# A change to a kernel

A Trainium2 kernel in Tile. Each change is traced through the code before it is run; then its result is given, and at the end why.

## The inputs

From the reference program:

~~~python
kernel_name = 'mk_macaron_d2_jaxref_r8_8c9dd1'
~~~

The reference program's inputs, by name, type and shape:

~~~text
L0_attn_x: float32 [4, 512, 128]
L0_attn_W_qkv: float32 [128, 3072]
L0_attn_RF: float32 [16, 64, 64]
L0_attn_W_out: float32 [1024, 128]
L0_attn_b_out: float32 [128]
L0_ffn_w_gate: float32 [16, 128]
L0_ffn_w1_e: float32 [16, 64, 128]
L0_ffn_w3_e: float32 [16, 64, 128]
L0_ffn_w2_e: float32 [16, 128, 64]
L0_ffn_w1_s: float32 [128, 128]
L0_ffn_w3_s: float32 [128, 128]
L0_ffn_w2_s: float32 [128, 128]
L1_attn_w_qkv: float32 [128, 3072]
L1_attn_w_o: float32 [1024, 128]
L1_attn_log_p: float32 [16, 1, 1]
L1_attn_log_a: float32 [16, 1, 1]
L1_attn_w1: float32 [32, 32]
L1_attn_b1: float32 [32]
L1_attn_w2: float32 [32, 16]
L1_attn_b2: float32 [16]
L1_ffn_Wg: float32 [128, 512]
L1_ffn_bg: float32 [512]
L1_ffn_Wu: float32 [128, 512]
L1_ffn_bu: float32 [512]
L1_ffn_Wd: float32 [512, 128]
L1_ffn_bd: float32 [128]
L1_ffn_Wq: float32 [128, 512]
L1_ffn_keys: float32 [4, 64, 2, 64]
L1_ffn_down_embed: float32 [512, 128]
L1_ffn_up_embed: float32 [512, 128]
~~~

## The kernel

This version passes the check below. Parts that the changes do not touch are left out, as marked.

~~~python
from contextlib import ExitStack
import numpy as np
import concourse.bass as bass
import concourse.tile as tile
from concourse import mybir
from concourse._compat import with_exitstack
from concourse.masks import make_identity
FP = mybir.dt.float32
AF = mybir.ActivationFunctionType
ALU = mybir.AluOpType
AX = mybir.AxisListType
PSUM = bass.MemoryType.PSUM
DRAM = bass.MemoryType.DRAM
P = 128
NB, SEQ, DIM = 4, 512, 128
NT = NB * SEQ // P
BT = SEQ // P
H, DH = 16, 64
NHP = H // 2
EPS_LN = 1e-5
NE, FE = 16, 64
NG = 4
NCH = NE * FE // P
PH, NK, TK, NX = 4, 64, 8, 512
NXC = NX // P
NEAR, NFAR = TK * NK, TK * TK
ALL = NEAR + NFAR
GQ = 8
XTOP = SEQ - GQ
RW = 640
KW = XTOP + P
GW = XTOP + 20
TW = XTOP + 72
ORDERED = {getattr(mybir.EngineType, e) for e in ("PE", "DVE", "Activation", "Pool")}
MASKED = -1.0e30
LOWEST = -3.0e38
TAKEN = -2.9e38
def bc(ap, axis, n):
    shape = list(ap.shape)
    shape.insert(axis, n)
    return ap.unsqueeze(axis).to_broadcast(shape)
# ... lines 42 to 47 stand in the diff
        nc = self.nc
        const = ctx.enter_context(tc.tile_pool(name="const", bufs=1, reuse_waits="tile"))
        self.const = const
        self.xs, self.pinned = [], False
        self.tokens()
        self.ident = const.tile([P, P], FP, tag="ident", name="ident")
        make_identity(nc, self.ident)
        self.nhalf = const.tile([P, BT], FP, tag="nhalf", name="nhalf")
        nc.vector.memset(self.nhalf, -0.5)
    def tokens(self):
        x_tok = self.t["x"].flatten_outer_dims()
        for i in range(NT):
# ... lines 60 to 63 left out
    def load(self, pool, name, shape, src, eng=None):
        w = pool.tile(shape, FP, tag=name, name=name)
        ins = (eng or self.nc.sync).dma_start(w, src)
        if self.pinned:
            self.tc.keep_in_program_order(ins)
        return w
# ... lines 70 to 74 left out
    def norm_T(self, blk, sb, ps, ps_tag, keep=None):
# ... lines 76 to 88 left out
    def norm_T_apply(self, blk, sb, ps, ps_tag, stats, keep=None, bufs=2):
        nc = self.nc
        mv, rs = stats
        pt = ps.tile([P, SEQ], FP, tag=ps_tag, name="ln_pt")
        for i in range(BT):
            if keep is None:
                xn = sb.tile([P, DIM], FP, tag="ln_xn", name="ln_xn")
            else:
                xn = keep[:, i, :DIM]
# ... lines 98 to 101 left out
        xT = sb.tile([P, SEQ], FP, tag="ln_xT", name="ln_xT", bufs=bufs)
        nc.scalar.copy(xT, pt)
        return xT
    def norm_stats(self, i, sb):
        nc = self.nc
        st = sb.tile([P, 6], FP, tag="lt_st", name="lt_st")
        mv = sb.tile([P, 2], FP, tag="lt_mv", name="lt_mv")
        nc.vector.bn_stats(st, self.xs[i])
        nc.vector.bn_aggr(mv, st)
        rs = sb.tile([P, 1], FP, tag="lt_rs", name="lt_rs")
        nc.gpsimd.tensor_scalar(rs, mv[:, 1:2], EPS_LN, None, ALU.add)
        nc.gpsimd.tensor_tensor(rs, rs, self.nhalf[:, 0:1], ALU.pow)
        return mv, rs
    def norm_apply(self, i, sb, stats):
        mv, rs = stats
# ... lines 117 to 126 stand in the diff
        nc = self.nc
        d = sd.tile([NE, SEQ], FP, tag="rows", name="rows")
        for a, rows in parts:
            nc.sync.dma_start(d[rows, :], a)
        w = sb.tile([P, NE // 2, SEQ], FP, tag="spread", name="spread")
        for o in range(2):
            at = d[o::2, :]
            at = bass.AP(at.tensor, at.offset, [[0, DH], *at.ap])
            nc.sync.dma_start(w[o * DH : (o + 1) * DH], at)
        return w
    def residual(self, i, psum, scale):
        self.nc.vector.scalar_tensor_tensor(self.xs[i], psum, scale, self.xs[i], ALU.mult, ALU.add)
# ... lines 139 to 147 left out
    def moe(self, between=None):
        nc, tc = self.nc, self.tc
        with (
            tc.tile_pool(name="m_sb", bufs=2, reuse_waits="tile") as sb,
            tc.tile_pool(name="m_d", bufs=2, space=DRAM) as sd,
            tc.tile_pool(name="m_ps", bufs=5, space=PSUM, reuse_waits="tile") as ps,
            tc.tile_pool(name="m_ps1", bufs=1, space=PSUM, reuse_waits="tile") as ps1,
            tc.tile_pool(name="m_po", bufs=2, space=PSUM, reuse_waits="tile") as pso,
        ):
            def gate(blk):
                xT = self.norm_T(blk, sb, ps, "mm")
                pl = ps1.tile([P, BT, NE], FP, tag="gate", name="pl")
# ... lines 160 to 209 left out
                ws = sb.tile([P, BT], FP, tag="ws", name="ws")
# ... lines 211 to 214 left out
                pc = ps1.tile([NE, SEQ], FP, tag="gate", name="pcT")
                for i in range(BT):
                    nc.tensor.transpose(pc[:, i * P : (i + 1) * P], w[:, i, :], self.ident)
                cT = sb.tile([NE, SEQ], FP, tag="cT", name="cT")
# ... lines 219 to 221 left out
                hT = sb.tile([P, NCH + 1, SEQ], FP, tag="hT", name="hT")
                for c in range(NCH + 1):
                    pg = ps.tile([P, SEQ], FP, tag="mm", name="pg")
                    nc.tensor.matmul(pg, self.w1[:, c * P : (c + 1) * P], xT, start=True, stop=True)
                    pu = ps.tile([P, SEQ], FP, tag="mm", name="pu")
# ... lines 227 to 235 left out
                    po = pso.tile([P, DIM], FP, tag="po", name="po")
# ... lines 237 to 261 left out
    def linear_fold(self, pool):
        nc, tc = self.nc, self.tc
        self.wf = wf = pool.tile([P, 2, H * DH], FP, tag="wf", name="wf")
# ... lines 265 to 268 left out
        with tc.tile_pool(name="af_ps", bufs=4, space=PSUM, reuse_waits="tile") as ps:
# ... lines 270 to 290 left out
    def linear_attn(self):
        nc, tc, wf = self.nc, self.tc, self.wf
        with (
            tc.tile_pool(name="a_w", bufs=1, reuse_waits="tile") as wp,
            tc.tile_pool(name="a_sb", bufs=2, reuse_waits="tile") as sb,
            tc.tile_pool(name="a_d", bufs=2, space=DRAM) as sd,
            tc.tile_pool(name="a_ps", bufs=5, space=PSUM, reuse_waits="tile") as ps,
            tc.tile_pool(name="a_po", bufs=3, space=PSUM, reuse_waits="tile") as pso,
# ... lines 299 to 305 left out
                xn = sb.tile([P, BT, DIM + 1], FP, tag="xn", name="xn")
# ... lines 307 to 315 left out
                        pk = ps.tile([P, SEQ], FP, tag="mm", name="pk")
# ... lines 317 to 325 left out
                    pq = ps.tile([P, SEQ], FP, tag="mm", name="pq")
# ... lines 327 to 334 left out
                    pu = pso.tile([P, n, DIM + 1], FP, tag="po", name="pu")
# ... lines 336 to 353 left out
                pd = pso.tile([P, SEQ], FP, tag="po", name="pd")
# ... lines 355 to 379 left out
                    pt = ps.tile([P, 4, P], FP, tag="mm", name="pt")
# ... lines 381 to 383 left out
                    pm = ps.tile([P, 4, DIM], FP, tag="mm", name="pm")
# ... lines 385 to 400 left out
                    py = pso.tile([P, DIM], FP, tag="po", name="py")
# ... lines 402 to 414 left out
    def peer_weights(self, pool, soon):
        t, nc = self.t, self.nc
        D = NX
        self.wg = self.load(pool, "wg", [P, D], t["Wg"])
        self.wu = self.load(pool, "wu", [P, D], t["Wu"])
        self.wd = self.load(pool, "wd", [P, D // P, DIM], t["Wd"].rearrange("(c p) o -> p c o", p=P))
        self.bg = self.load(pool, "bg", [P, D // P], t["bg"])
        self.bu = self.load(pool, "bu", [P, D // P], t["bu"])
        self.bd = self.load(pool, "bd", [P, DIM], t["bd"].partition_broadcast(P))
        nc.gpsimd.tensor_scalar(self.bd, self.bd, 0.5, None, ALU.mult)
        self.downT = self.load(pool, "downT", [P, NX], t["downT"])
        self.up = self.load(pool, "up", [P, NXC, DIM], t["up"].rearrange("(c p) o -> p c o", p=P))
        self.wsim = pool.tile([P, 2 * PH * NK], FP, tag="wsim", name="wsim")
        self.wqT = self.load(soon, "wqT", [P, PH, DIM], t["WqT"].rearrange("(c p) i -> p c i", p=P))
        self.kT = self.load(soon, "keysT", [P, PH, NK], t["keysT"])
    def peer_fold(self):
        nc, tc = self.nc, self.tc
        with tc.tile_pool(name="pf_ps", bufs=1, space=PSUM, reuse_waits="tile") as ps:
            for odd in range(2):
                r = slice(odd * NK, (odd + 1) * NK)
                pm = ps.tile([P, PH, NK], FP, tag=f"pm{odd}", name="pm")
                for k in range(PH):
                    nc.tensor.matmul(
                        pm[:, k, :], self.wqT[r, k, :], self.kT[r, k, :], start=True, stop=True
# ... lines 439 to 452 stand in the diff
                    u.stats = self.norm_T_stats(blk, sb)
                def norm(u):
                    u.xT = self.norm_T_apply(u.blk, sb, ps, "mm", u.stats, bufs=1)
                    u.hT = sb.tile([P, NXC, SEQ], FP, tag="hT", name="hT")
                    u.sP = sb.tile([P, NXC, SEQ], FP, tag="sP", name="sP")
                def quarter(u, c):
                    pq = ps.tile([P, 2 * PH * NK], FP, tag="mm", name="psim")
                    nc.tensor.matmul(
                        pq, u.xT[:, c * P : (c + 1) * P], self.wsim, start=True, stop=True
                    )
                    sim = sb.tile([P, 2, PH, NK], FP, tag="sim", name="sim", bufs=4)
                    nc.scalar.copy(sim.rearrange("p a h k -> p (a h k)"), pq)
                    u.sims.append(sim)
                    cols = slice(c * P, (c + 1) * P)
                    pg = ps.tile([P, SEQ], FP, tag="mm", name="pg")
                    nc.tensor.matmul(pg, self.wg[:, cols], u.xT, start=True, stop=True)
                    pd = ps.tile([P, SEQ], FP, tag="mm", name="pd")
                    nc.tensor.matmul(pd, self.downT[:, cols], u.xT, start=True, stop=True)
                    pu = ps.tile([P, SEQ], FP, tag="mm", name="pu")
                    nc.tensor.matmul(pu, self.wu[:, cols], u.xT, start=True, stop=True)
                    g = sb.tile([P, SEQ], FP, tag="g", name="g")
                    nc.scalar.activation(g, pg, AF.Silu, bias=self.bg[:, c : c + 1])
                    nc.scalar.activation(u.sP[:, c, :], pd, AF.Silu)
# ... lines 476 to 593 stand in the diff
                e.turn()
                d.select()
                f.norm(i - 2)
                d.heads()
                f.scores(i - 3, 0)
                e.weigh()
                e.finish()
                f.copies(i - 3, 0)
                f.turned(i - 2)
                b.take(0)
                f.scores(i - 3, 1)
                f.copies(i - 3, 1)
# ... lines 606 to 612 stand in the diff
                if 0 < blk < NB:
                    blocks[blk].quarter(part)
                f.scores(i - 3, 2)
                f.copies(i - 3, 2)
                nc.scalar.preload_act_table_set("natural_log_exp_and_others")
                b.norm8()
# ... lines 619 to 623 left out
                if part == 1 and 0 < blk + 1 < NB:
# ... lines 625 to 628 left out
    def attn_weights(self, pool, first):
# ... lines 630 to 637 left out
        for q in range(4):
            at = slice(q * H2, (q + 1) * H2)
# ... lines 640 to 686 left out
        self.near = keep.tile([4, H, TW], FP, tag="near", name="near")
        for q in range(4):
            nc.sync.dma_start(self.near[q], rows1[:, 3 - q : 3 - q + TW])
    def peer_and_scores(self, sd):
        nc, tc = self.nc, self.tc
        with (
            tc.tile_pool(name="q_1", bufs=1, reuse_waits="tile") as s1,
            tc.tile_pool(name="q_sb", bufs=2, reuse_waits="tile") as sb,
            tc.tile_pool(name="q_s", bufs=4, reuse_waits="tile") as ss,
            tc.tile_pool(name="q_ps2", bufs=2, space=PSUM, reuse_waits="tile") as ps2,
        ):
            kT = {}
            class Tile:
                def __init__(u, n):
                    u.n, (u.b, u.ib) = n, divmod(n, BT)
                    u.J = (u.ib + 1) * P
                    u.stats = self.norm_stats(n, sb)
                def norm(u):
                    u.xn = self.norm_apply(u.n, sb, u.stats)
                def turned(u, ps):
                    u.xT = self.norm_turn(u.xn, sb, ps)
# ... lines 708 to 718 left out
                        p = ps.tile([P, 2, 2, P], FP, tag="mm", name="p")
# ... lines 720 to 742 left out
                        pv = ps.tile([P, SEQ], FP, tag="mm", name="pv")
# ... lines 744 to 773 left out
            class Then:
                def __init__(u, ps):
                    u.ps = ps
                def stats(u, n):
                    if 0 <= n < NT:
                        self.tiles.append(Tile(n))
                def norm(u, n):
                    if 0 <= n < NT:
                        self.tiles[n].norm()
                def turned(u, n):
                    if 0 <= n < NT:
                        self.tiles[n].turned(u.ps)
                def rotate(u, n, s):
                    if 0 <= n < NT:
                        self.tiles[n].rotate(s, u.ps)
                def rotated(u, n, s):
                    if 0 <= n < NT:
                        self.tiles[n].rotated(s)
                def scores(u, n, t):
                    if 0 <= n < NT:
                        self.tiles[n].scores(t)
                def copies(u, n, t):
                    if 0 <= n < NT:
                        self.tiles[n].copies(t)
                def values_in(u, n):
# ... lines 799 to 811 stand in the diff
            tc.manual_schedule(engines=ORDERED),
        ):
            vs = {}
            class Pair:
                def __init__(u, unit, g0):
                    u.unit, u.t, u.g0, u.n = unit, unit.t, g0, (4, 2, 1, 1)[unit.t.ib]
                    g1 = g0 + 2 * u.n - 1
                    u.gs = [g1 - k for k in range(2 * u.n)]
                    u.q0 = unit.q0 + g1 * GQ
                    u.J = u.t.ib * P + u.q0 + GQ
# ... lines 822 to 830 stand in the diff
                            bass.AP(
                                x.tensor, x.offset, [[SEQ, 4 * H], [-4 * H * SEQ, m], [1, J]]
                            ),
                        )
# ... lines 835 to 841 stand in the diff
                    ):
                        kind = int(step > 0)
                        pitch = (SEQ, TW)[kind]
                        nc.sync.dma_start(
                            G[kind::2, :, :J],
                            bass.AP(x.tensor, x.offset, [[pitch, 4 * H], [step, m], [1, J]]),
                        )
                    u.G = [G.rearrange("p (n s) w -> p s n w", s=4)[:, s, :, :J] for s in range(4)]
                def load(u):
                    J, m = u.J, 2 * u.n
                    u.F = sf.tile([P, m, SEQ // u.n], FP, tag="F", name="F")
                    for half in range(2):
                        x = u.t.S[u.q0 + 4 * half : u.q0 + 4 * half + 4]
                        nc.sync.dma_start(
                            u.F[half::2, :, :J],
                            bass.AP(
                                x.tensor, x.offset, [[SEQ, 4 * H], [-GQ * H * SEQ, m], [1, J]]
                            ),
                        )
                def masks(u):
                    J = u.J
                    base = self.kz[:, u.off : u.off + J]
                    win = bass.AP(base.tensor, base.offset, [base.ap[0], [GQ, 2 * u.n], [1, J]])
                    nc.gpsimd.tensor_tensor(u.F[:, :, :J], u.F[:, :, :J], win, ALU.add)
                    if J < u.t.J:
                        nc.gpsimd.memset(u.F[:, :, J : u.t.J], 0.0)
                def mix1(u, busy):
                    J, n, u.busy = u.J, u.n, busy
                    ph = psh.tile([P, 4, n, SEQ // n], FP, tag="four", name="ph")
                    for x in range(4):
                        for r in range(4):
                            at = slice(32 * r, 32 * (r + 1))
                            nc.tensor.matmul(
                                ph[32 * x : 32 * (x + 1), r, :, :J],
                                self.w1s[at],
                                u.G[x ^ 1][at],
                                start=True,
# ... lines 879 to 885 stand in the diff
                        x = ht
                    nc.scalar.activation(ht, x, AF.Gelu, bias=self.b1)
                def mix2(u):
                    J = u.J
                    pf = [ps.tile([P, u.n, SEQ // u.n], FP, tag="one", name="pf") for _ in range(2)]
                    for r in range(4):
                        for c in range(2):
                            at = slice(c * DH, (c + 1) * DH)
                            nc.tensor.matmul(
                                pf[c][32 * r : 32 * (r + 1), :, :J],
                                self.w2b[at].rearrange("p h a -> p (h a)"),
                                u.ht[at, r, :, :J],
# ... lines 898 to 914 left out
                def exps(u):
                    mn, sm = u.unit.mn, u.unit.sm
                    for k, g in enumerate(u.gs):
                        F = u.F[:, k, : u.J]
                        nc.scalar.activation(
                            F,
                            F,
                            AF.Exp,
                            bias=mn[:, g : g + 1],
                            scale=-1.0,
                            accum_out=sm[:, g : g + 1],
                        )
                def turn(u):
                    nj, m = u.t.ib + 1, 2 * u.n
                    if not u.g0:
                        wT = s1.tile([P, BT * H * DH], FP, tag="wT", name="wT")
                        u.unit.wT = wT[:, : nj * H * u.unit.nq].rearrange(
                            "p (j h q) -> p j h q", j=nj, h=H
                        )
                    w, j1 = min(m, 4), 4 // min(m, 4)
                    for j0 in range(0, nj, j1):
                        js = range(j0, min(j0 + j1, nj))
                        for s0 in range(0, m, w):
                            pt = ps.tile([P, SEQ], FP, tag="one", name="pt")
                            for j in js:
                                for s in range(w):
                                    at = ((j - j0) * w + s) * P
                                    nc.tensor.transpose(
                                        pt[:, at : at + P],
                                        u.F[:, m - 1 - s0 - s, j * P : (j + 1) * P],
                                        self.ident,
                                    )
                            q = (u.g0 + s0) * GQ
                            nc.vector.tensor_copy(
                                u.unit.wT[:, js.start : js.stop, :, q : q + w * GQ].rearrange(
                                    "p j h (r q) -> p j h r q", q=2
                                ),
                                pt[:, : len(js) * w * P].rearrange(
                                    "p (j r h q) -> p j h r q", j=len(js), h=H, q=2
                                ),
                            )
            class Unit:
                def __init__(u, t, q0):
                    u.t, u.q0, u.nq = t, q0, P if t.ib < 2 else P // 2
                    u.ng = u.nq // GQ
# ... lines 960 to 966 stand in the diff
                    nc.vector.reciprocal(u.sm, u.sm)
                def norms(u):
                    pn = ps.tile([u.ng, P], FP, tag="one", name="pn")
                    nc.tensor.transpose(pn, u.sm, self.ident)
                    sT = sb.tile([u.ng, H, 2, 4], FP, tag="sT", name="sT")
                    nc.vector.tensor_copy(sT, pn.rearrange("g (r h q) -> g h q r", h=H, q=2))
                    d = sd.tile([H, u.nq], FP, tag="sd", name="sd")
# ... lines 974 to 976 left out
                    u.rn = sb.tile([P, NHP, u.nq], FP, tag="rn", name="rn")
                    for o in range(2):
                        at = d[o::2, :]
                        at = bass.AP(at.tensor, at.offset, [[0, DH], *at.ap])
                        nc.sync.dma_start(u.rn[o * DH : (o + 1) * DH], at)
# ... lines 982 to 988 stand in the diff
                            for j in range(nj):
                                for o in range(2):
                                    h = 2 * c + o
                                    nc.tensor.matmul(
                                        po[o * DH : (o + 1) * DH, c, :],
                                        vs[u.t.n - u.t.ib + j][:, h * DH : (h + 1) * DH],
# ... lines 995 to 998 left out
                        to, rn = [
                            v.rearrange("p c (g q r) -> p c g q r", q=2, r=4)
                            for v in (u.t.aT[:, :, u.q0 + x : u.q0 + x + nq], u.rn[:, :, x : x + nq])
                        ]
                        po = po.rearrange("p c (g r q) -> p c g q r", q=2, r=4)
                        nc.vector.tensor_tensor(to, po, rn, ALU.mult)
            def project(t):
                py = ps.tile([P, DIM], FP, tag="one", name="py")
                for c in range(NHP):
                    nc.tensor.matmul(
                        py,
                        t.aT[:, c, :],
                        self.awo[:, c, :],
                        start=(c == 0),
# ... lines 1013 to 1049 stand in the diff
                    if p is p.unit.parts[-1]:
                        n = max(k + 1, p.unit.end + 5)
# ... lines 1052 to 1073 stand in the diff
    n = Net(ctx, tc, t)
    aw = ctx.enter_context(tc.tile_pool(name="aw", bufs=1, reuse_waits="tile"))
    pw = ctx.enter_context(tc.tile_pool(name="pw", bufs=1, reuse_waits="tile"))
    nd = ctx.enter_context(tc.tile_pool(name="nd", bufs=1, space=DRAM))
    projections = ExitStack()
    qw = projections.enter_context(
        tc.tile_pool(name="qw", bufs=1, side="right", reuse_waits="tile")
    )
    with tc.tile_pool(name="mw", bufs=1, reuse_waits="tile") as mw:
        n.moe_weights(mw)
        with (
            tc.tile_pool(name="lw", bufs=1, reuse_waits="tile") as lw,
            tc.tile_pool(name="k_sb", bufs=1, reuse_waits="tile") as ks,
            tc.tile_pool(name="k_d", bufs=1, space=DRAM) as kd,
        ):
            def between(ps):
# ... lines 1090 to 1092 left out
                n.peer_weights(pw, mw)
# ... lines 1094 to 1096 left out
            n.linear_fold(mw)
        n.peer_fold()
        n.linear_attn()
        n.moe()
# ... lines 1101 to 1111 stand in the diff
    ang = np.outer(np.arange(SEQ, dtype=f), inv).astype(f).T
    return np.concatenate([np.cos(ang)] * 4), np.concatenate([np.sin(ang)] * 4)
def laid_out(i):
    def cat(*a):
# ... lines 1116 to 1118 left out
    a["w1T"] = cat(i["L0_ffn_w1_e"].reshape(NE * FE, DIM).T, i["L0_ffn_w1_s"].T)
    a["w3T"] = cat(i["L0_ffn_w3_e"].reshape(NE * FE, DIM).T, i["L0_ffn_w3_s"].T)
    a["w2T"] = np.concatenate(
        [i["L0_ffn_w2_e"].transpose(0, 2, 1).reshape(NE * FE, DIM), i["L0_ffn_w2_s"].T]
# ... lines 1123 to 1134 left out
    keys = i["L1_ffn_keys"].transpose(2, 0, 3, 1).reshape(PH, 2, NK, NK)
# ... lines 1136 to 1162 left out
~~~

## The check

Each version is built for the chip and then run in the instruction-level simulator with its race detector on. The run must end, and the outputs must be finite and agree with the reference within bounds. A version can fail by a data race, a semaphore race, a deadlock, NaN or inf, wrong values, a read of memory that it has not written, or a refusal by the build. The simulator fills memory that was never written with NaN and refuses most reads of bytes that still belong to an earlier tile. Tile gives a tile its slot at its first write; tiles of one tag take their slots in the order in which the code first writes them, while other ready work may be reordered; a deadlock over slots is found when the kernel is built.

## Change 1, to the kernel above

~~~diff
--- before.py
+++ after.py
@@ -42,6 +42,122 @@
 def rows(q):
     a = q % 4 * 2 * H + q // 4
     return slice(a, a + 2 * H - 1, 2)
+class Route:
+    def __init__(u, net, i, sb, ps, tag, spare=False):
+        u.net, u.nc, u.i, u.sb, u.ps, u.tag, u.spare = net, net.nc, i, sb, ps, tag, spare
+    def best(u):
+        nc, sb = u.nc, u.sb
+        u.top8 = sb.tile([P, 2, PH, TK], FP, tag="best", name="best")
+        for h in range(PH):
+            nc.vector.max(u.top8[:, 1, h, :], u.sim[:, 1, h, :])
+            nc.vector.max(u.top8[:, 0, h, :], u.sim[:, 0, h, TK:])
+    def near(u):
+        nc, sb = u.nc, u.sb
+        u.al = sb.tile([P, PH, NEAR + 2 * NFAR], FP, tag="al", name="al")
+        for h in range(PH):
+            nc.gpsimd.tensor_tensor(
+                u.al[:, h, :NEAR].rearrange("p (i j) -> p i j", j=NK),
+                bc(u.sim[:, 0, h, :TK], 2, NK),
+                bc(u.sim[:, 1, h], 1, TK),
+                ALU.add,
+            )
+    def far(u):
+        nc = u.nc
+        for k, x in enumerate((u.top8[:, 0], u.sim[:, 0, :, :TK])):
+            at = NEAR + k * NFAR
+            nc.gpsimd.tensor_tensor(
+                u.al[:, :, at : at + NFAR].rearrange("p h (i j) -> p h i j", j=TK),
+                bc(x, 3, TK),
+                bc(u.top8[:, 1], 2, TK),
+                ALU.add,
+            )
+    def tops(u, *heads):
+        if not heads[0]:
+            u.top = u.sb.tile([P, PH, TK], FP, tag="top", name="top")
+        for h in heads:
+            u.nc.vector.max(u.top[:, h, :], u.al[:, h, NEAR:])
+        if heads[-1] == PH - 1:
+            u.least = u.sb.tile([P, PH], FP, tag="least", name="least")
+            u.nc.vector.tensor_scalar(u.least, u.top[:, :, 0], -1.0, None, ALU.mult)
+    def replace(u, *heads):
+        if not heads[0]:
+            u.rep = u.sb.tile([P, PH, ALL], FP, tag="rep", name="rep", bufs=1 if u.spare else 2)
+        for h in heads:
+            u.nc.vector.match_replace(
+                u.rep[:, h, :], u.top[:, h, :], u.al[:, h, :ALL], LOWEST
+            )
+    def take(u, half):
+        for h in (2 * half, 2 * half + 1):
+            u.tops(h)
+            u.replace(h)
+    def norm8(u):
+        nc, sb = u.nc, u.sb
+        ex = sb.tile([P, PH, TK], FP, tag="ex", name="ex")
+        u.z = sb.tile([P, PH], FP, tag="z", name="z")
+        for h in range(PH):
+            nc.scalar.activation(
+                ex[:, h, :],
+                u.top[:, h, :],
+                AF.Exp,
+                bias=u.least[:, h : h + 1],
+                accum_out=u.z[:, h : h + 1],
+            )
+        nc.scalar.activation(u.z, u.z, AF.Ln)
+    def shift(u):
+        nc = u.nc
+        nc.vector.tensor_tensor(u.z, u.least, u.z, ALU.subtract)
+    def exps(u):
+        nc = u.nc
+        if u.spare:
+            u.wt = u.al[:, :, :ALL]
+        else:
+            u.wt = u.sb.tile([P, PH, ALL], FP, tag="wt", name="wt")
+        for h in range(PH):
+            nc.scalar.activation(
+                u.wt[:, h, :], u.al[:, h, :ALL], AF.Exp, bias=u.z[:, h : h + 1]
+            )
+    def select(u):
+        u.nc.vector.scalar_tensor_tensor(u.wt, u.rep, TAKEN, u.wt, ALU.is_lt, ALU.mult)
+    def heads(u):
+        nc, sb = u.nc, u.sb
+        nc.gpsimd.tensor_tensor(u.wt[:, 0:2], u.wt[:, 0:2], u.wt[:, 2:4], ALU.add)
+        u.ws = sb.tile([P, ALL + 1], FP, tag="ws", name="ws", bufs=1 if u.spare else 2)
+        nc.gpsimd.tensor_tensor(u.ws[:, :ALL], u.wt[:, 0], u.wt[:, 1], ALU.add)
+        x = u.net.xs[u.i]
+        nc.gpsimd.tensor_tensor(x, x, u.net.bd, ALU.add)
+    def last(u):
+        nc = u.nc
+        ws = u.ws
+        nc.vector.tensor_reduce(
+            ws[:, ALL : ALL + 1], ws[:, NEAR - 1 : ALL], AX.X, ALU.add
+        )
+        nc.vector.tensor_copy(ws[:, NEAR - 1 : NEAR], ws[:, ALL : ALL + 1])
+    def turn(u):
+        nc, ps = u.nc, u.ps
+        u.pw = ps.tile([P, NXC, P], FP, tag=u.tag, name="pw")
+        for c in range(NXC):
+            nc.tensor.transpose(u.pw[:, c, :], u.ws[:, c * P : (c + 1) * P], u.net.ident)
+        u.po = ps.tile([P, DIM], FP, tag=u.tag, name="po")
+        for c in range(NXC):
+            nc.tensor.matmul(
+                u.po,
+                u.hT[:, c, :],
+                u.net.wd[:, c, :],
+                start=(c == 0),
+                stop=False,
+            )
+    def weigh(u):
+        nc, sb = u.nc, u.sb
+        u.cT = sb.tile([P, NXC, P], FP, tag="cT", name="cT", bufs=1 if u.spare else 2)
+        nc.vector.tensor_tensor(u.cT, u.pw, u.sP, ALU.mult)
+    def finish(u):
+        nc = u.nc
+        for c in range(NXC):
+            nc.tensor.matmul(
+                u.po, u.cT[:, c, :], u.net.up[:, c, :], start=False, stop=(c == NXC - 1)
+            )
+    def add(u):
+        u.net.residual(u.i, u.po, 0.5)
 class Net:
     def __init__(self, ctx, tc, t):
         self.tc, self.nc, self.t = tc, tc.nc, t
@@ -117,10 +233,10 @@
         xn = sb.tile([P, DIM], FP, tag="lt_xn", name="lt_xn")
         self.nc.vector.tensor_scalar(xn, self.xs[i], mv[:, 0:1], rs, ALU.subtract, ALU.mult)
         return xn
-    def norm_turn(self, xn, sb, ps):
-        pt = ps.tile([P, P], FP, tag="mm", name="lt_pt")
+    def norm_turn(self, xn, sb, ps, tag="mm", bufs=2):
+        pt = ps.tile([P, P], FP, tag=tag, name="lt_pt")
         self.nc.tensor.transpose(pt, xn, self.ident)
-        xT = sb.tile([P, P], FP, tag="lt_xT", name="lt_xT")
+        xT = sb.tile([P, P], FP, tag="lt_xT", name="lt_xT", bufs=bufs)
         self.nc.scalar.copy(xT, pt)
         return xT
     def spread(self, sb, sd, parts):
@@ -439,14 +555,14 @@
                     )
                 dst = self.wsim.rearrange("p (k o n) -> p k o n", o=2, n=NK)
                 nc.vector.tensor_copy(dst[:, :, odd, :], pm)
-    def peer(self, then=None):
+    def peer(self, then):
         nc, tc = self.nc, self.tc
         with (
             tc.tile_pool(name="p_sb", bufs=2, reuse_waits="tile") as sb,
-            tc.tile_pool(name="p_ps", bufs=4 if then else 8, space=PSUM, reuse_waits="tile") as ps,
+            tc.tile_pool(name="p_ps", bufs=4, space=PSUM, reuse_waits="tile") as ps,
             tc.manual_schedule(engines=ORDERED),
         ):
-            blocks, state = {}, {}
+            blocks = {}
             class Block:
                 def __init__(u, blk):
                     u.blk, u.sims = blk, []
@@ -476,118 +592,22 @@
                     nc.vector.scalar_tensor_tensor(
                         u.hT[:, c, :], pu, self.bu[:, c : c + 1], g, ALU.add, ALU.mult
                     )
-            class Route:
-                def __init__(u, i):
-                    u.i, (u.blk, u.k) = i, divmod(i, BT)
-                    u.sim = blocks[u.blk].sims[u.k]
-                def best(u):
-                    u.top8 = sb.tile([P, 2, PH, TK], FP, tag="best", name="best")
-                    for h in range(PH):
-                        nc.vector.max(u.top8[:, 1, h, :], u.sim[:, 1, h, :])
-                        nc.vector.max(u.top8[:, 0, h, :], u.sim[:, 0, h, TK:])
-                def sums(u):
-                    u.al = sb.tile([P, PH, NEAR + 2 * NFAR], FP, tag="al", name="al")
-                    for h in range(PH):
-                        nc.gpsimd.tensor_tensor(
-                            u.al[:, h, :NEAR].rearrange("p (i j) -> p i j", j=NK),
-                            bc(u.sim[:, 0, h, :TK], 2, NK),
-                            bc(u.sim[:, 1, h], 1, TK),
-                            ALU.add,
-                        )
-                    for k, x in enumerate((u.top8[:, 0], u.sim[:, 0, :, :TK])):
-                        at = NEAR + k * NFAR
-                        nc.gpsimd.tensor_tensor(
-                            u.al[:, :, at : at + NFAR].rearrange("p h (i j) -> p h i j", j=TK),
-                            bc(x, 3, TK),
-                            bc(u.top8[:, 1], 2, TK),
-                            ALU.add,
-                        )
-                def take(u, half):
-                    if not half:
-                        u.top = sb.tile([P, PH, TK], FP, tag="top", name="top")
-                        u.rep = sb.tile([P, PH, ALL], FP, tag="rep", name="rep")
-                    for h in (2 * half, 2 * half + 1):
-                        nc.vector.max(u.top[:, h, :], u.al[:, h, NEAR:])
-                        nc.vector.match_replace(
-                            u.rep[:, h, :], u.top[:, h, :], u.al[:, h, :ALL], LOWEST
-                        )
-                    if half:
-                        u.least = sb.tile([P, PH], FP, tag="least", name="least")
-                        nc.vector.tensor_scalar(u.least, u.top[:, :, 0], -1.0, None, ALU.mult)
-                def norm8(u):
-                    ex = sb.tile([P, PH, TK], FP, tag="ex", name="ex")
-                    u.z = sb.tile([P, PH], FP, tag="z", name="z")
-                    for h in range(PH):
-                        nc.scalar.activation(
-                            ex[:, h, :],
-                            u.top[:, h, :],
-                            AF.Exp,
-                            bias=u.least[:, h : h + 1],
-                            accum_out=u.z[:, h : h + 1],
-                        )
-                    nc.scalar.activation(u.z, u.z, AF.Ln)
-                def shift(u):
-                    nc.vector.tensor_tensor(u.z, u.least, u.z, ALU.subtract)
-                def exps(u):
-                    u.wt = sb.tile([P, PH, ALL], FP, tag="wt", name="wt")
-                    for h in range(PH):
-                        nc.scalar.activation(
-                            u.wt[:, h, :], u.al[:, h, :ALL], AF.Exp, bias=u.z[:, h : h + 1]
-                        )
-                def select(u):
-                    wf = u.wt.rearrange("p h k -> p (h k)")
-                    nc.vector.scalar_tensor_tensor(
-                        wf, u.rep.rearrange("p h k -> p (h k)"), TAKEN, wf, ALU.is_lt, ALU.mult
-                    )
-                def heads(u):
-                    nc.gpsimd.tensor_tensor(u.wt[:, 0:2], u.wt[:, 0:2], u.wt[:, 2:4], ALU.add)
-                    u.ws = sb.tile([P, ALL + 1], FP, tag="ws", name="ws")
-                    nc.gpsimd.tensor_tensor(u.ws[:, :ALL], u.wt[:, 0], u.wt[:, 1], ALU.add)
-                    x = self.xs[u.i]
-                    nc.gpsimd.tensor_tensor(x, x, self.bd, ALU.add)
-                def last(u):
-                    ws = u.ws
-                    nc.vector.tensor_reduce(
-                        ws[:, ALL : ALL + 1], ws[:, NEAR - 1 : ALL], AX.X, ALU.add
-                    )
-                    nc.vector.tensor_copy(ws[:, NEAR - 1 : NEAR], ws[:, ALL : ALL + 1])
-                def turn(u):
-                    u.pw = ps.tile([P, NXC, P], FP, tag="mm", name="pw")
-                    for c in range(NXC):
-                        nc.tensor.transpose(u.pw[:, c, :], u.ws[:, c * P : (c + 1) * P], self.ident)
-                    hT = blocks[u.blk].hT
-                    u.po = ps.tile([P, DIM], FP, tag="mm", name="po")
-                    for c in range(NXC):
-                        nc.tensor.matmul(
-                            u.po,
-                            hT[:, c, u.k * P : (u.k + 1) * P],
-                            self.wd[:, c, :],
-                            start=(c == 0),
-                            stop=False,
-                        )
-                def weigh(u):
-                    u.cT = sb.tile([P, NXC, P], FP, tag="cT", name="cT")
-                    sP = blocks[u.blk].sP
-                    nc.vector.tensor_tensor(u.cT, u.pw, sP[:, :, u.k * P : (u.k + 1) * P], ALU.mult)
-                def finish(u):
-                    for c in range(NXC):
-                        nc.tensor.matmul(
-                            u.po, u.cT[:, c, :], self.up[:, c, :], start=False, stop=(c == NXC - 1)
-                        )
-                def add(u):
-                    self.residual(u.i, u.po, 0.5)
             blocks[0] = Block(0)
             blocks[0].norm()
             for c in range(BT):
                 blocks[0].quarter(c)
-            more = then(ps) if then else None
+            f = then(ps)
             tiles = {}
             no = type("No", (), {"__getattr__": lambda u, name: lambda *a: None})()
-            for i in range(-3, NT + (3 if then else 1)):
+            for i in range(-3, NT + 3):
                 if i + 3 < NT:
-                    tiles[i + 3] = Route(i + 3)
+                    blk, k = divmod(i + 3, BT)
+                    u = tiles[i + 3] = Route(self, i + 3, sb, ps, "mm")
+                    u.sim = blocks[blk].sims[k]
+                    u.hT, u.sP = [
+                        x[:, :, k * P : (k + 1) * P] for x in (blocks[blk].hT, blocks[blk].sP)
+                    ]
                 a, b, c, d, e = [tiles.get(i + k, no) for k in (3, 2, 1, 0, -1)]
-                f = more or no
                 blk, part = divmod(i + 4, BT)
                 c.shift()
                 c.exps()
@@ -606,7 +626,8 @@
                 a.best()
                 e.add()
                 f.stats(i - 1)
-                a.sums()
+                a.near()
+                a.far()
                 b.take(1)
                 f.rotate(i - 2, 1)
                 f.rotated(i - 2, 1)
@@ -799,13 +820,13 @@
                     if 0 <= n < NT:
                         self.tiles[n].values_in(u.ps)
             self.peer(Then)
-    def attn(self):
+    def attn(self, out):
         nc, tc = self.nc, self.tc
         with (
             tc.tile_pool(name="t_1", bufs=1, reuse_waits="tile") as s1,
             tc.tile_pool(name="t_sb", bufs=2, reuse_waits="tile") as sb,
             tc.tile_pool(name="t_f", bufs=10, reuse_waits="tile") as sf,
-            tc.tile_pool(name="t_g", bufs=3, reuse_waits="tile") as sg,
+            tc.tile_pool(name="t_e", bufs=2, reuse_waits="tile") as se,
             tc.tile_pool(name="t_d", bufs=4, space=DRAM) as sd,
             tc.tile_pool(name="t_ph", bufs=1, space=PSUM, reuse_waits="tile") as psh,
             tc.tile_pool(name="t_ps", bufs=4, space=PSUM, reuse_waits="tile") as ps,
@@ -822,9 +843,16 @@
                     u.off = XTOP - u.t.ib * P - u.q0
                 def load_hidden(u):
                     J, m = u.J, 4 * u.n
+                    w = rows4.pop(0)
+                    rows4.append(w)
                     if u.n == 1:
-                        w = fixed.pop(0)
-                        fixed.append(w)
+                        if w not in fixed:
+                            fixed.append(w)
+                            x = self.near
+                            nc.sync.dma_start(
+                                w[1::2],
+                                bass.AP(x.tensor, x.offset, [[TW, 4 * H], [0, m], [1, GW]]),
+                            )
                         x, to = u.t.S[u.q0 + 4 : u.q0 + 8], w[0::2, 0, u.off : u.off + J]
                         nc.sync.dma_start(
                             bass.AP(to.tensor, to.offset, [to.ap[0], [GW + 4, m], [1, J]]),
@@ -835,7 +863,10 @@
                         ats = [u.off + 4 * s for s in range(m)]
                         u.G = [w[:, s : s + 1, a : a + J] for s, a in enumerate(ats)]
                         return
-                    G = sg.tile([P, m, SEQ // u.n], FP, tag="G", name="G")
+                    if w in fixed:
+                        fixed.remove(w)
+                    G = w.rearrange("p m j -> p (m j)")[:, : 4 * SEQ]
+                    G = G.rearrange("p (m j) -> p m j", m=m)
                     for x, at, step in (
                         (u.t.S[u.q0 + 4 : u.q0 + 8], 0, -4 * H * SEQ),
                         (self.near[:, :, u.off :], u.off, 4),
@@ -879,7 +910,7 @@
                                 stop=True,
                                 tile_position=(32 * r, 32 * x),
                             )
-                    u.ht = sb.tile([P, 4, n, SEQ // n], FP, tag="ht", name="ht", bufs=3)
+                    u.ht = sb.tile([P, 4, n, SEQ // n], FP, tag="ht", name="ht")
                     x, ht = ph[:, :, :, :J], u.ht[:, :, :, :J]
                     if busy:
                         nc.vector.tensor_copy(ht, x)
@@ -960,7 +991,7 @@
                     u.mn = sb.tile([P, u.ng], FP, tag="mn", name="mn", bufs=3)
                     u.parts = [Pair(u, g) for g in range(0, u.ng, (8, 4, 2, 2)[t.ib])]
                 def softmax(u):
-                    u.sm = sb.tile([P, u.ng], FP, tag="sm", name="sm")
+                    u.sm = sb.tile([P, u.ng], FP, tag="sm", name="sm", bufs=2)
                     for p in u.parts:
                         p.exps()
                 def invert(u):
@@ -982,7 +1013,7 @@
                 def values(u):
                     nj, nq = u.t.ib + 1, P // 2
                     if not u.q0:
-                        u.t.aT = sb.tile([P, NHP, P], FP, tag="aT", name="aT")
+                        u.t.aT = s1.tile([P, NHP, P], FP, tag="aT", name="aT")
                     for x in range(0, u.nq, nq):
                         po = ps.tile([P, NHP, nq], FP, tag="one", name="po")
                         for c in range(NHP):
@@ -1013,37 +1044,90 @@
                         stop=(c == NHP - 1),
                     )
                 self.residual(t.n, py, 1.0)
-            fixed = [s1.tile([P, 4, GW], FP, tag=f"fixed{k}", name="fixed") for k in range(3)]
-            def fix(w):
-                x = self.near
-                for k in range(4):
-                    nc.sync.dma_start(
-                        w[1::2, k, :], bass.AP(x.tensor, x.offset, [[TW, 4 * H], [1, GW]])
-                    )
+            rows4 = [s1.tile([P, 4, GW], FP, tag=f"rows4_{k}", name="rows4") for k in range(3)]
+            fixed = []
+            class Experts(Route):
+                def __init__(u, i):
+                    Route.__init__(u, self, i, se, ps, "one", True)
+                    u.stats = self.norm_stats(i, se)
+                def norm(u):
+                    u.xn = self.norm_apply(u.i, se, u.stats)
+                def turned(u):
+                    u.xT = self.norm_turn(u.xn, se, ps, "one", 4)
+                def keys(u):
+                    pq = ps.tile([P, 2 * PH * NK], FP, tag="one", name="psim")
+                    nc.tensor.matmul(pq, u.xT, self.wsim, start=True, stop=True)
+                    u.sim = se.tile([P, 2, PH, NK], FP, tag="sim", name="sim", bufs=1)
+                    nc.scalar.copy(u.sim.rearrange("p a h k -> p (a h k)"), pq)
+                def dense(u):
+                    u.pd = pd = psh.tile([P, 4, NXC, P], FP, tag="four", name="pd")
+                    for k, w in enumerate((self.downT, self.wg, self.wu)):
+                        for c in range(NXC):
+                            nc.tensor.matmul(
+                                pd[:, k, c, :],
+                                w[:, c * P : (c + 1) * P],
+                                u.xT,
+                                start=True,
+                                stop=True,
+                            )
+                    u.sP = se.tile([P, NXC, P], FP, tag="sP", name="sP", bufs=1)
+                    u.hT = se.tile([P, NXC, P], FP, tag="hT", name="hT", bufs=1)
+                    nc.scalar.activation(u.sP, pd[:, 0], AF.Silu)
+                    for c in range(NXC):
+                        nc.scalar.activation(
+                            u.hT[:, c, :], pd[:, 1, c, :], AF.Silu, bias=self.bg[:, c : c + 1]
+                        )
+                def gate(u):
+                    for c in range(NXC):
+                        nc.vector.scalar_tensor_tensor(
+                            u.hT[:, c, :],
+                            u.pd[:, 2, c, :],
+                            self.bu[:, c : c + 1],
+                            u.hT[:, c, :],
+                            ALU.add,
+                            ALU.mult,
+                        )
+                def store(u):
+                    nc.sync.dma_start(out[u.i * P : (u.i + 1) * P, :], self.xs[u.i])
+                    stored.append(u.i)
             units = [Unit(t, q) for t in self.tiles for q in range(0, P, P if t.ib < 2 else P // 2)]
             pairs = [p for u in units for p in u.parts]
-            todo, late = {}, {}
+            todo, middle, late, stored = {}, {}, {}, []
             def at(k, f, *a):
                 todo.setdefault(k, []).append((f, a))
-            lead, lag = 2, 2
-            turns, busy = [], False
-            for k in range(-lead, len(pairs) + lag + 12):
-                n = k + lead
-                if 0 <= k < len(fixed):
-                    fix(fixed[k])
+            waiting, mixed, turns = list(pairs), {}, []
+            ready, routed, last_u = [], None, None
+            last, dense, busy, k = -9, -1, False, -2
+            def load(n):
                 if n < len(pairs):
-                    p = pairs[n]
-                    p.load_hidden()
-                    p.load()
-                    if p is p.unit.parts[0] and not p.unit.q0:
-                        v = s1.tile([P, H * DH], FP, tag=f"v{p.t.ib}", name="v", bufs=2)
-                        nc.sync.dma_start(v, p.t.v)
-                        vs[p.t.n] = v
-                second = pairs[k - lag] if 0 <= k - lag < len(pairs) else None
+                    pairs[n].load_hidden()
+                    pairs[n].load()
+            def values_of(t):
+                v = s1.tile([P, H * DH], FP, tag="v", name="v", bufs=6)
+                nc.sync.dma_start(v, t.v)
+                vs[t.n] = v
+            def finished(t):
+                u = Experts(t.n)
+                at(k + 1, u.norm)
+                end(k + 1, u.turned)
+                end(k + 2, ready.append, u)
+            def end(k, f, *a):
+                late.setdefault(k, []).append((f, a))
+            def run(todo):
+                for f, a in todo.pop(k, ()):
+                    f(*a)
+            load(0)
+            load(1)
+            k = 0
+            while len(stored) < NT:
+                if waiting and dense != k:
+                    load(len(pairs) - len(waiting) + 2)
+                second = mixed.pop(k - 2, None)
+                if second and second is second.unit.parts[0] and not second.unit.q0:
+                    values_of(second.t)
                 if second and not second.busy:
                     second.mix2()
-                for f, a in todo.pop(k, ()):
-                    f(*a)
+                run(todo)
                 if turns and turns[0][1] <= k:
                     p = turns.pop(0)[0]
                     p.turn()
@@ -1052,22 +1136,57 @@
                         at(n, p.unit.values)
                         if p.unit.q0 + p.unit.nq == P:
                             at(n + 1, project, p.t)
+                            end(n + 1, finished, p.t)
+                run(middle)
                 if second and second.busy:
                     second.mix2()
-                if 0 <= k < len(pairs):
-                    pairs[k].mix1(busy)
-                if 0 <= k + 1 < len(pairs):
-                    pairs[k + 1].masks()
-                for f, a in late.pop(k, ()):
-                    f(*a)
-                busy = second is not None and second is second.unit.parts[-1]
-                if busy:
-                    full = second.unit
+                if dense == k:
+                    last_u.dense()
+                elif waiting:
+                    p = waiting.pop(0)
+                    p.mix1(busy)
+                    mixed[k] = p
+                    if waiting:
+                        waiting[0].masks()
+                run(late)
+                full = second.unit if second and second is second.unit.parts[-1] else None
+                experts = None
+                if routed and k >= routed.soonest and (full or not waiting and not mixed):
+                    experts, routed = routed, None
+                busy = full is not None or experts is not None
+                if experts:
+                    nc.scalar.preload_act_table_set("natural_log_exp_and_others")
+                    experts.norm8()
+                if full:
                     full.softmax()
                     full.end = k
-                    late[k + 2] = [(full.invert, ())]
+                    end(k + 2, full.invert)
                     at(k + 3, full.norms)
                     turns.extend((p, k + 2) for p in full.parts)
+                if experts:
+                    u = last_u = experts
+                    last, dense = k, k + 3
+                    middle[k + 1] = [(u.shift, ()), (u.exps, ())]
+                    at(k + 4, u.select)
+                    end(k + 5, u.gate)
+                    end(k + 4, u.heads)
+                    end(k + 6, u.last)
+                    at(k + 7, u.turn)
+                    at(k + 7, u.weigh)
+                    end(k + 7, u.finish)
+                    at(k + 8, u.add)
+                    at(k + 11, u.store)
+                if not routed and ready and k >= last:
+                    u = routed = ready.pop(0)
+                    at(k + 1, u.keys)
+                    at(k + 2, u.best)
+                    end(k + 2, u.near)
+                    end(k + 3, u.far)
+                    end(k + 3, u.tops, 0, 1, 2, 3)
+                    end(k + 4, u.replace, 0, 1)
+                    end(k + 5, u.replace, 2, 3)
+                    u.soonest = k + 5
+                k += 1
 @with_exitstack
 def net(ctx: ExitStack, tc: tile.TileContext, t: dict, out: bass.AP):
     nc = tc.nc
@@ -1101,11 +1220,7 @@
     with tc.tile_pool(name="sd", bufs=NT, space=DRAM) as sd:
         n.peer_and_scores(sd)
         projections.close()
-        n.attn()
-    n.peer()
-    out_tok = out.flatten_outer_dims()
-    for i in range(NT):
-        (nc.sync if i % 2 else nc.scalar).dma_start(out_tok[i * P : (i + 1) * P, :], n.xs[i])
+        n.attn(out.flatten_outer_dims())
 def rope_tables():
     f = np.float32
     inv = f(1.0) / np.power(f(10000.0), np.arange(0, DH, 2, dtype=f) / f(DH))
~~~

### Trace

1. The hunks in order.
 - `Route` becomes a module class taking `sb`, `ps`, `tag` and `spare`; `sums` splits into `near`/`far`, and `tops`/`replace` into per-head calls.
 - `norm_turn` gains `tag` and `bufs`.
 - `peer` always takes `then`, and its routes get `sim` whole and `hT` and `sP` as slices.
 - `attn(out)` drops pool `t_g` and adds `t_e` (bufs=2).
 - `load_hidden` rotates three `rows4` tiles, used as either form.
 - `ht` goes from 3 to 2 bufs, `aT` moves to `s1` with one buffer, `v` becomes one tag with 6.
 - `Experts` is added, with PSUM tags "one" and "four".
 - The step loop gets `middle`, `dense` and `routed`.
 - The tail drops the second `peer()` and the final stores; `store` writes `out`.

2. `Route` inside `peer`. `take(0)` runs `tops(0)`, `replace(0)`, `tops(1)`, `replace(1)`; `tops` allocates `top` when `heads[0]` is 0, and `replace` allocates `rep` likewise. `take(1)` ends with head 3, which writes `least`. `norm8` reads `least` after `b.take(1)`. The `hT` slice `x[:, :, k*P:(k+1)*P]`, then `u.hT[:, c, :]`, is the old index. Same arithmetic as before.

3. Space in `attn`, per partition. Removed: `G` 3 × 8192, one `ht` 8192, one `aT` 4096, `v` from 8 to 6 buffers 8192, together 45056. Added by `t_e`: `al` 2 × 10240, `rep` 9216, `ws` 2308, `cT`, `sim`, `sP`, `hT` 2048 each, `lt_xT` 4 × 512, `lt_xn` 2 × 512, `best` 2 × 256, and some small tiles: about 44 KiB. Growth is near zero, and the total of the remaining pools cannot be formed.

4. PSUM in `attn`. `psh` holds "four" with bufs=1: `[P, 4, n, SEQ // n]` is 8192 bytes, four banks. `pd` `[P, 4, NXC, P]` is also 8192 bytes. `ps` has four banks. The eight banks are full, so `pd` and every `ph` share one slot.

5. Timing of the first expert, by hand. Tile 0 has 2 pairs, tile 1 has 4, tiles 2 and 3 have two units of 4 each: 22 pairs in batch 0. Tile 0 is mixed at k=0,1; `second` at k=3 is its last part, so `full.end` = 3. Its turns run at 5 and 6, with `n = max(7, 8)` = 8: `values` at 8, `project` and `finished` at 9. `ready.append` comes late at 11, and `routed` is set in that same step, with `soonest` = 16. Units become full at 7 (tile 1), 11 (2a), 15 (2b) and 19 (3a). The first step with `full` and k >= 16 is k=19, so e=19 and `dense` = 22.

6. What step 19 schedules: `last_u.dense()` at 22 in place of `mix1`; `end(k + 5, u.gate)`, late at 24; `turns.extend((p, k + 2) ...)` for four parts of 3a. Unit 2b's four parts turn at 17 to 20, so 3a's turn at 21, 22, 23 and 24.

7. Question: who frees `pd` before the next `ph`? `dense` writes `pd` on PE at 22. ACT reads `pd[:, 0]` and `pd[:, 1]`; `gate` on DVE reads `u.pd[:, 2, c, :]`, late at 24. At k=23 `dense == k` is false and `waiting` still holds pairs 22 to 87 (pairs 0 to 21 were mixed at k=0..21). So `p.mix1(busy)` at 23 first-writes a new "four" tile. Its matmuls must wait until `pd` is released, hence for `gate`.

8. Can `gate` run while PE stands at `mix1` of step 23? `ORDERED` contains PE and DVE, and `tc.manual_schedule(engines=ORDERED)` keeps both in code order. DVE work placed between them in the code at step 24:
 - `second` is `mixed.pop(22)`, absent, since step 22 was the dense step. So there is no `mix2` at 24, which closes that path.
 - `turns[0][1] <= k` holds for the fourth part of 3a. `p.turn()` issues `nc.tensor.transpose(pt...)` on PE, behind the blocked `mix1`, then `nc.vector.tensor_copy(u.unit.wT..., pt...)` on DVE. This precedes `run(late)`.
 - `full` at 23 (3b's last part, mixed at 21) sets `busy`, so `mix1` at 24 also issues `nc.vector.tensor_copy(ht, x)` from a still later `ph`, again ahead of `gate`.

9. The cycle. PE: `mix1`(23) waits for the slot of `pd`. That slot waits for `gate`. `gate` sits on DVE behind the copy of `pt` from step 24. That copy waits for a transpose that sits on PE behind `mix1`(23). No other "four" slot exists, and DVE may not reorder. The Trainium skill describes the VectorE queue as strict FIFO, which agrees. The second copy, of `ht` at 24, closes a like cycle by itself.

10. Might `gate` be placed earlier by another line? `end(k, f, *a)` appends to `late[k]`, and `run(late)` follows `mix1` in each step. `gate` is named only once, with k + 5. No other reader or release of `pd` helps, because the release depends on every accessor.

11. Remaining places, briefly. `v` with 6 buffers: the seventh load comes at the second part of tile 6, after tile 3's last `values`, which follows its end by about 6 steps. `aT` with one buffer: `project` of tile 3 precedes tile 4's `values` in code by one step. `sim` with one buffer is read last by `far` at late k+3, and the next `keys` comes with a later `routed`. `ws` column `ALL` is written by `last` before it is copied to `NEAR - 1`; `turn` reads only columns 0 to 511. The `rows4` tiles get their near half rewritten when `w not in fixed`. None of these shows a fault.

12. Weighing. The slot cycle over "four" follows from program order alone at steps 22 to 24, on every schedule that honours `ORDERED`, and it is met when the build assigns slots, before any data exists. The forecast is a deadlock found by the build.

Verdict before the run: it deadlocks (chance of passing: 4 in 100).

### Result

The version deadlocked.

~~~text
DeadlockException: Deadlock detected!
Tile ph_8085 (needed by I-8086, InstMatmult from kernel.py::905) is waiting for a slot of tag 'four' of pool 't_ph' (bufs=1); all of that tag's slots are held by pd_8017.
Tile F_8301 (needed by I-8302, InstDMACopy from kernel.py::886) is waiting for a slot of tag 'F' (without tag= or offset=, a tile's tag is its name) of pool 't_f' (bufs=10); all of that tag's slots are held by F_7465, F_7530, F_7582, F_7682, F_7738, F_7803, F_7860, F_8055, F_8127, F_8172.
Tile v_8841 (needed by I-8842, InstDMACopy from kernel.py::1107) is waiting for a slot of tag 'v' (without tag= or offset=, a tile's tag is its name) of pool 't_1' (bufs=6); all of that tag's slots are held by v_6615, v_6722, v_6934, v_7533, v_8175, v_8410.
If the tiles on a line above must be live at the same time, raise bufs= for their tag or give some of them another tag.
  line 1274, in kernel: with tile.TileContext(nc) as tc:
~~~

## Trying a fix

Step 9 found it: `ph_8085` waits on PE for `pd_8017`, whose `gate` is late at e+5; it belongs at e+3. By count, `lt_xT` (bufs=4) would need a fifth slot when tile 12 turns at 83, before tile 8's `dense` at 88, so normalising moves to routing.

~~~diff
--- before.py
+++ after.py
@@ -1108,8 +1108,5 @@
                 vs[t.n] = v
             def finished(t):
-                u = Experts(t.n)
-                at(k + 1, u.norm)
-                end(k + 1, u.turned)
-                end(k + 2, ready.append, u)
+                end(k + 2, ready.append, t.n)
             def end(k, f, *a):
                 late.setdefault(k, []).append((f, a))
@@ -1169,5 +1166,5 @@
                     middle[k + 1] = [(u.shift, ()), (u.exps, ())]
                     at(k + 4, u.select)
-                    end(k + 5, u.gate)
+                    end(k + 3, u.gate)
                     end(k + 4, u.heads)
                     end(k + 6, u.last)
@@ -1178,5 +1175,7 @@
                     at(k + 11, u.store)
                 if not routed and ready and k >= last:
-                    u = routed = ready.pop(0)
+                    u = routed = Experts(ready.pop(0))
+                    u.norm()
+                    u.turned()
                     at(k + 1, u.keys)
                     at(k + 2, u.best)
~~~

`gate` now follows `dense` in the same step, before any later `ph` or DVE copy, and waits only for earlier ACT work. Normalising at routing keeps at most two `lt_xT` tiles live and adds no space; `xs` is final by then. `v`, `aT`, `F` and `rep` keep their releases ahead of reuse by count. SBUF fit and left-out lines, likely sound, remain the risk. Chance of passing: 85 in 100.

The patched version gave wrong values.

~~~text
output 0 (4, 512, 128): relative error 6.447e+01 (under 2e-2 is asked for); farthest at (0, 28, 41): -18033.77734375 for -11.886592864990234
~~~

### A second try, on top of the first

The run shows the first try's deadlock gone; a fault that it hid now shows. Output row (0, 28) lies in tile 0's first `Pair`: `g0` is 0, `n` is 4, so it covers queries 0 to 63 and has `J` = 64. The old loop began at k=-2 and, at k=-1, called `pairs[k + 1].masks()` for pair 0. The change starts at k=0, and its `waiting[0].masks()` comes after `waiting.pop(0)`, so pair 1 is the first one masked. Pair 0 keeps its future keys, and columns 64 to 127 of its `F` are never zeroed, though `turn` transposes all 128. Stale bytes there likely made -18033.78. The repair must mask pair 0 once, after its load and before `mix2`. Every later pair is masked by the step that mixes its predecessor, dense steps included.

~~~diff
--- before.py
+++ after.py
@@ -1116,4 +1116,5 @@
             load(0)
             load(1)
+            pairs[0].masks()
             k = 0
             while len(stored) < NT:
~~~

Pair 0 gets its mask addition and its zeros, as under the old loop, ahead of `mix2` at step 2. The call puts two Pool instructions first, which wait only for the loads of `F` and the mask table, so no slot cycle can arise and no space is added. The risk left is a value fault elsewhere that this error covered; the recount of the expert steps and of `rows4` finds none. Chance of passing: 91 in 100.

The patched version passed the check.

The patched version passed, so both orders hold in the simulator; it was not run on a chip. The `gate` and `masks` lines each cure their fault and leave the other work in its order. The first try says that `gate` waits only for earlier ACT work; it also reads `u.pd[:, 2, c, :]` and so waits for the PE matmuls of `dense`, which stand before it in the same step. The move of normalising to routing was tested by no run alone and gives up the early preparation of waiting tiles; by count, `bufs=5` for `lt_xT` would also do, at 512 bytes per partition. The tie of -18033.78 to stale bytes stays a likelihood: `masks` restores both the mask addition and the zeros, and no run separates the two.

## Why change 1 failed

The first fault turns on one rule: with one slot for a tag and kept engine order, the last reader of a tile must not stand on its engine behind work that needs the next tile of that tag, or anything queued behind that tile's first write. A reader that stands in the code before that first write is safe from this, as long as neither it nor anything ahead of it on its own engine waits, directly or through other engines or slots, for work behind that write. The cycle is read from the code, and the message confirms who holds the slot and who waits for it. Before the change only `ph` tiles used `four`, and each was read in `mix1` itself, the step that wrote it. The build stops while the instructions are being ordered, so for that version no program exists and nothing reaches a chip.

The second fault is one of a missing instruction. A loop that works one item ahead needs its lead-in: whatever a step does for the next item has to be done for item 0 before the first step. The old range from `-lead` supplied it. The new code replaced it with `load(0)` and `load(1)` and left out the masking. No deadlock or race shows this, since every instruction that is there is well ordered; here only the comparison with the reference did. The order of engines plays no part, so a program built without that call lacks the mask anywhere that it runs.

The trace in hindsight. The forecast of a deadlock was right. Steps 5 to 9 decided it: the message confirms the pair `ph`/`pd`, and a recount gives the same numbers for the first experts.

Step 11 is false in "comes at the second part of tile 6": the load is tied to `second is second.unit.parts[0]`, the first part of that tile, when its second stage runs. Its order after tile 3's last `values` still holds on paper, at step 32 against 29. The message's wait on `v` does not show a fault of its own.

The trace did not see the second fault. Step 1 lists the new loop variables but not the new start of the loop, and no step compares what k=-2 and k=-1 used to do with `load(0)` and `load(1)`. The run after the first try brought it out, as wrong values.

Step 11 also leaves out `lt_xT`, of which step 3 counts four buffers. At most three experts start in each batch of four tiles, so the waiting tiles grow in number, and by count a fifth is needed at step 83. No run tested that. The space total of step 3 could not be formed; the patched version built, which settles that it fits.

To carry over. When a new tile shares a one-buffer PSUM tag with a tile of an in-order schedule, place its last reader in the code before the next first write of that tag where you can, and check that neither that reader nor anything ahead of it on its own engine waits, directly or through other engines or slots, for that write or for work behind it. When a loop that works ahead gets a new start, list everything that its removed first steps did for item 0.
